# A change to a kernel

A Trainium2 kernel in raw Bass. Each change is traced through the code before it is run; then its result is given, and at the end why.

## The inputs

From the reference program:

~~~python
kernel_name = 'mk_hybrid_d1_jaxref_r8_f5af06'
~~~

The reference program's inputs, by name, type and shape:

~~~text
L0_attn_a_x: float32 [8, 512, 128]
L0_attn_a_norm_w: float32 [128]
L0_attn_a_Wq: float32 [128, 128]
L0_attn_a_Wk: float32 [128, 128]
L0_attn_a_Wv: float32 [128, 128]
L0_attn_a_Wqf: float32 [8, 16]
L0_attn_a_Wkf: float32 [8, 16]
L0_attn_a_Wout: float32 [256, 128]
L0_attn_b_xk: float32 [4, 128, 128]
L0_attn_b_xv: float32 [4, 128, 128]
L0_attn_b_time_decay: float32 [128, 1]
L0_attn_b_time_first: float32 [128, 1]
L0_attn_b_time_mix_k: float32 [1, 1, 128]
L0_attn_b_time_mix_v: float32 [1, 1, 128]
L0_attn_b_time_mix_r: float32 [1, 1, 128]
L0_attn_b_Wk: float32 [128, 128]
L0_attn_b_Wv: float32 [128, 128]
L0_attn_b_Wr: float32 [128, 128]
L0_attn_b_Wo: float32 [128, 128]
L0_ffn_router_w: float32 [128, 8]
L0_ffn_router_b: float32 [8]
L0_ffn_w1: float32 [8, 128, 1024]
L0_ffn_w2: float32 [8, 512, 128]
~~~

## The kernel

This version passes the check below. Parts that the changes do not touch are left out, as marked.

~~~python
import concourse.bass as bass
from concourse import mybir
from contextlib import ExitStack
F32 = mybir.dt.float32
BF16 = mybir.dt.bfloat16
I32 = mybir.dt.int32
U32 = mybir.dt.uint32
ALU = mybir.AluOpType
ACT = mybir.ActivationFunctionType
AX = mybir.AxisListType
P = 128
B = 8
T = 512
TPB = T // P
NT = B * TPB
H = 16
HD = P // H
FEAT = 16
WIN = 64
NW = T // WIN
NP = H // 2
PARTS = 3
ROWS = 6 * HD
BIAS = 2 * ROWS
SROWS = BIAS + 2 * PARTS
NEG = -1.0e30
# ... lines 27 to 32 stand in the diff
EPS_LIN = 1e-6
EPS_RWKV = 1e-8
K_CLAMP = 60.0
PRODUCTS = [(0, 0), (0, 1), (0, 2), (1, 0), (1, 1), (2, 0)]
class Chain:
    def __init__(self, engine, sem):
        self.engine, self.sem, self.base, self.n = engine, sem, 0, 0
    def at(self, base):
        self.base, self.n = base, 0
    def link(self, ins):
        self.n += 1
        ins.then_inc(self.sem, 1)
        self.engine.wait_ge(self.sem, self.base + self.n)
def layernorm_stats(nc, ch, x, stats, mv):
# ... lines 47 to 49 left out
    for t in range(NT):
        last = nc.vector.bn_aggr(mv[:, t, :], stats[:, t, :])
    return last
def build(nc, x_in, norm_w, Wq, Wk, Wv, Wqf, Wkf, Wout, xk_in, xv_in, time_decay, time_first,
          mix_k, mix_v, mix_r, Wk_b, Wv_b, Wr_b, Wo_b, router_w, router_b, w1, w2, out):
    x_tiles = x_in.rearrange("b (t p) d -> p (b t) d", p=P)
    out_tiles = out.rearrange("b (t p) d -> p (b t) d", p=P)
# ... lines 57 to 64 stand in the diff
        X = sb("X", [P, NT, P])
        ident = sb("ident", [P, P])
        identb = sb("identb", [P, P], BF16)
        mv = sb("mv", [P, NT, 2])
        rstd = sb("rstd", [P, NT])
        stats = sb("stats", [P, NT, 6])
        half = sb("half", [P, NT])
        slot_idx = sb("slot_idx", [P, NT], U32)
        expert = sb("expert", [1, SLOTS], I32)
        pmax = sb("pmax", [P, NT])
        build_prep(nc, x_tiles, norm_w, Wq, Wk, Wv, Wqf, Wkf, X, ident, identb, mv, rstd, stats, half,
                   parts_dram, v_dram)
# ... lines 77 to 96 stand in the diff
    NL = 4 * len(LIN)
    NU = NL + 4
    LOADS = 6 * len(PRODUCTS) + 1
    with ExitStack() as ctx:
        def sb(name, shape, dt=F32):
            return ctx.enter_context(nc.sbuf_tensor(name, shape, dt))
        def sem(name):
            return ctx.enter_context(nc.semaphore(name))
        def both(name):
            return [sem(name + "_even"), sem(name + "_odd")]
        sc = ctx.enter_context(nc.psum_tensor("scores", [P, 2, 1024], F32))
        acc = ctx.enter_context(nc.psum_tensor("acc", [P, 2, 2, T], F32))
# ... lines 109 to 122 left out
        loaded, nm_stored, nm_loaded = both("loaded"), both("negmax_stored"), both("negmax_loaded")
        vpad_s = both("vpad_ready")
        zero_s, const_s, pch, vch = sem("zeroed"), sem("consts"), sem("pool_steps"), sem("dve_steps")
        masked_s = sem("lin_masked")
        sp_go, pool_go, pe_go = sem("sp_goes"), sem("pool_goes"), sem("pe_goes")
        mjob, tjob, ujob = sem("max_scores"), sem("max_transposed"), sem("scores_ready")
        maxed, split_s, exped, pv_s = sem("max_done"), sem("negmax_ready"), sem("weights_ready"), sem("unit_summed")
        norm_s = (sem("lin_normalised"), sem("win_normalised"))
        block = ctx.enter_context(nc.Block())
        @block.sync
        def _(sp):
            sp.wait_ge(zero_s, 1)
            with sp.Fori(0, B // 2) as i:
                for u in range(2):
                    b = i * 2 + u
                    sp.wait_ge(pv_s, b * NU)
                    sp.sem_inc(sp_go, 1)
                    sp.wait_ge(vpad_s[u], i * 4)
                    sp.sem_inc(sp_go, 1)
                    for hh in range(2):
                        for c, (kp, qp) in enumerate(PRODUCTS):
                            lo = hh * ROWS + c * HD
                            for dst, which, part in ((qs[u][lo:lo + HD, hh, :, :], 0, qp),
                                                     (ks[u][lo:lo + HD, :, WIN:], 1, kp),
                                                     (k2s[u][lo:lo + HD, :, :], 2, kp)):
                                sp.dma_start(dst, parts_dram[which, bass.ds(b, 1), part, 64 * hh:64 * hh + 64, :]
                                             .rearrange("b (h d) t -> (b d) h t", d=HD)).then_inc(loaded[u], 16)
                    sp.dma_start(v[u][:], v_dram[bass.ds(b, 1)].rearrange("b p w n -> p (b w) n")).then_inc(loaded[u], 16)
        @block.gpsimd
        def _(pool):
# ... lines 153 to 157 left out
            pool.sem_inc(zero_s, 1)
# ... lines 159 to 177 left out
            with pool.Fori(0, B // 2) as i:
                for u in range(2):
                    pool.wait_ge(loaded[u], i * (16 * LOADS) + 16 * LOADS)
# ... lines 181 to 249 left out
        def _(pe):
            pe.wait_ge(const_s, 5)
            pe.sem_inc(pv_s, NU)
            def lin_scores(u, j, slot, a):
                p = j + 4 * a
                for kc, col in LIN[slot]:
                    for hh in range(2):
                        at = T * hh + col
                        mm = nc.tensor.matmul(sc[:, a, at:at + T - P * kc], k2s[u][:, p, P * kc:P * kc + P],
                                              qs[u][0:BIAS, hh, p, P * kc:], start=True, stop=True)
                return mm
            def win_scores(u, j, a):
                p = j + 4 * a
                for f in range(2):
# ... lines 264 to 266 left out
                    for w in range(4 * f, 4 * f + 4):
                        mm = nc.tensor.matmul(sc[:, a, P * w:P * w + P], ks[u][:, p, WIN * w:WIN * w + P],
# ... lines 269 to 271 left out
            def sums(u, n):
# ... lines 273 to 279 left out
                for x, (w, col, width, at) in enumerate(todo):
                    for which in range(2):
                        for a in range(2):
                            for hh in range(2):
                                g = a + 2 * hh
                                lhsT = ones[:, j, :] if which else vpad[u][:, w, g, j, :]
                                mm = nc.tensor.matmul(acc[32 * g:32 * g + 32, k, which, col:col + width], lhsT,
# ... lines 287 to 290 left out
            with pe.Fori(0, B // 2) as i:
                for u in range(2):
                    b = i * 2 + u
                    pe.wait_ge(loaded[u], i * (16 * LOADS) + 16 * LOADS)
                    pe.wait_ge(exped, i * (4 * NU) + 2 * u * NU)
                    for m in range(NP):
                        if m >= 2:
                            pe.wait_ge(maxed, i * (2 * NP) + u * NP + m - 1)
                        for f in range(2):
# ... lines 300 to 302 left out
                            for w in range(4 * f, 4 * f + 4):
                                for hh in range(2):
                                    mm = nc.tensor.matmul(sc[WIN * hh:WIN * hh + WIN, m % 2, P * w:P * w + P],
# ... lines 306 to 308 left out
                        mm.then_inc(mjob, 1)
                    pe.wait_ge(maxed, i * (2 * NP) + u * NP + NP)
                    pe.sem_inc(pe_go, 1)
                    nc.tensor.transpose(sc[0:NP * NW, 1, 0:P], mx[:, u, :, :].rearrange("p m w -> p (m w)"), ident[:])\
                        .then_inc(tjob, 1)
                    for n in range(NU + 1):
# ... lines 315 to 326 left out
                        if n >= 1:
# ... lines 328 to 334 left out
                                pe.wait_ge(masked_s, i * (4 * NL) + 2 * u * NL + 2 * m + 2)
                            else:
                                pe.wait_ge(exped, i * (4 * NU) + 2 * u * NU + 2 * m + 2)
                            mm = sums(u, m)
                            mm.then_inc(pv_s, 1)
# ... lines 340 to 357 stand in the diff
            for b in range(B):
                if b >= 2:
                    pe.wait_ge(add_s, b - 1)
                for t in range(TPB):
                    for k in range(2):
                        mm = nc.tensor.matmul(ps[:, b % 2, P * t:P * t + P], Y[:, b, k, P * t:P * t + P], wo[:, k, :],
                                              start=k == 0, stop=k == 1)
# ... lines 365 to 371 stand in the diff
                nc.vector.tensor_tensor(x, ps[:, b % 2, :], x, ALU.add).then_inc(add_s, 1)
def norm_scale(nc, pool, ch, mv, rstd, half):
    ch.link(nc.gpsimd.tensor_scalar(rstd[:], mv[:, :, 1], EPS_LN, None, ALU.add))
    return nc.gpsimd.tensor_tensor(rstd[:], rstd[:], half[:], ALU.pow)
def build_route(nc, name, X, xn, ident, mv, rstd, stats, half, router_w, router_b, slot_idx, expert, pmax,
                xs_dram, weights):
    with ExitStack() as ctx:
        def sb(n, shape, dt=F32):
            return ctx.enter_context(nc.sbuf_tensor(f"{name}_{n}", shape, dt))
        def sem(n):
            return ctx.enter_context(nc.semaphore(f"{name}_{n}"))
        trp = ctx.enter_context(nc.psum_tensor(f"{name}_trp", [P, 2, T], F32))
        logit_ps = ctx.enter_context(nc.psum_tensor(f"{name}_logit_ps", [P, NT, E], F32))
        cnt_ps = ctx.enter_context(nc.psum_tensor(f"{name}_cnt_ps", [P, 2, 512], F32))
        xT = sb("xT", [P, 2, T])
# ... lines 387 to 392 left out
        before, oneb = sb("before", [P, P], BF16), sb("oneb", [P, P], BF16)
        ones = sb("ones", [P, E * NT])
        tot, cum, place = (sb(n, [P, E, NT]) for n in ("tot", "cum", "place"))
        count, tiles, end, off = (sb(n, [P, E]) for n in ("count", "tiles", "end", "off"))
        steps = sb("steps", [P, NT])
        slotno = sb("slotno", [1, SLOTS])
        ended, past = sb("ended", [1, SLOTS, E]), sb("past", [1, SLOTS])
        slotf = sb("slotf", [P, NT])
# ... lines 401 to 406 stand in the diff
        block = ctx.enter_context(nc.Block())
        @block.sync
        def _(sp):
            sp.dma_start(rw[:], router_w).then_inc(r_in, 16)
            sp.dma_start(rb[:], router_b.partition_broadcast(P)).then_inc(r_in, 16)
# ... lines 412 to 418 stand in the diff
        def _(pool):
            ch = Chain(pool, pch)
            ch.link(nc.gpsimd.memset(before[:], 1.0))
            nc.gpsimd.affine_select(out=before[:], in_=before[:], compare_op=ALU.is_gt, fill=0.0, base=0,
                                    pattern=[[1, P]], channel_multiplier=-1).then_inc(const_s, 1)
            nc.gpsimd.memset(oneb[:], 1.0).then_inc(const_s, 1)
            nc.gpsimd.memset(ones[:], 1.0).then_inc(const_s, 1)
            nc.gpsimd.iota(weight[:], [[-1, E]], base=E, channel_multiplier=0,
                           allow_small_or_imprecise_dtypes=True).then_inc(const_s, 1)
            nc.gpsimd.iota(steps[:], [[P, NT]], base=0, channel_multiplier=0,
                           allow_small_or_imprecise_dtypes=True).then_inc(const_s, 1)
            ch.link(nc.gpsimd.iota(slotno[:], [[1, SLOTS]], base=0, channel_multiplier=0,
# ... lines 431 to 436 stand in the diff
                                             in_=xn[:, t, :], in_offset=None).then_inc(sorted_s, 16)
            pool.wait_ge(sorted_s, 16 * NT)
        @block.scalar
        def _(act):
            for b in range(B):
                act.wait_ge(tr_s, b + 1)
                if b >= 2:
                    act.wait_ge(logit_s, b - 1)
                nc.scalar.activation(xT[:, b % 2, :], trp[:, b % 2, :], ACT.Copy).then_inc(xT_s, 1)
            act.wait_ge(shift_s, 1)
            nc.scalar.activation(ex[:], ex[:], ACT.Exp).then_inc(exp_s, 1)
        @block.tensor
        def _(pe):
            pe.wait_ge(r_in, 32)
            for b in range(B + 1):
                if b < B:
                    pe.wait_ge(xn_s, b + 1)
# ... lines 454 to 460 stand in the diff
                    for t in range(TPB):
                        mm = nc.tensor.matmul(logit_ps[:, TPB * (b - 1) + t, :], xT[:, (b - 1) % 2, P * t:P * t + P],
                                              rw[:], start=True, stop=True)
                    mm.then_inc(logit_s, 1)
            pe.wait_ge(hot_s, 1)
            pe.wait_ge(const_s, 2)
            h = hotb[:].rearrange("p e t -> p (e t)")
            nc.tensor.matmul(cnt_ps[:, 0, 0:E * NT], before[:], h, start=True, stop=True).then_inc(cnt_s, 1)
            nc.tensor.matmul(cnt_ps[:, 1, 0:E * NT], oneb[:], h, start=True, stop=True).then_inc(cnt_s, 1)
        @block.vector
        def _(dve):
            V = nc.vector
            ch = Chain(dve, vch)
            layernorm_stats(nc, ch, X, stats, mv).then_inc(stat_s, 1)
# ... lines 475 to 481 stand in the diff
            dve.wait_ge(const_s, 5)
            wide = [P, NT, E]
            ch.link(V.tensor_tensor(logit[:], logit_ps[:], rb[:].unsqueeze(1).broadcast_to(wide), ALU.add))
            ch.link(V.tensor_reduce(best[:], logit[:], AX.X, ALU.max))
            top = best[:].unsqueeze(2).broadcast_to(wide)
            V.tensor_tensor(ex[:], logit[:], top, ALU.subtract).then_inc(shift_s, 1)
            ch.link(V.tensor_tensor(eq[:], logit[:], top, ALU.is_equal))
            ch.link(V.tensor_tensor(cand[:], eq[:], weight[:].unsqueeze(1).broadcast_to(wide), ALU.mult))
            ch.link(V.tensor_reduce(total[:], cand[:], AX.X, ALU.max))
            ch.link(V.tensor_tensor(hot[:].rearrange("p e t -> p t e"), cand[:], total[:].unsqueeze(2).broadcast_to(wide),
                                    ALU.is_equal))
            V.tensor_copy(hotb[:], hot[:]).then_inc(hot_s, 1)
# ... lines 494 to 499 stand in the diff
                                         tot[:].rearrange("p e t -> p (e t)"), 0.0, ALU.mult, ALU.add))
            ch.link(V.tensor_reduce(count[:], tot[:], AX.X, ALU.add))
            ch.link(V.tensor_tensor(place[:], count[:].unsqueeze(2).broadcast_to([P, E, NT]),
                                    steps[:].unsqueeze(1).broadcast_to([P, E, NT]), ALU.is_gt))
            ch.link(V.tensor_reduce(tiles[:], place[:], AX.X, ALU.add))
# ... lines 505 to 514 left out
            ch.link(V.tensor_reduce(slotf[:], place[:].rearrange("p e t -> p t e"), AX.X, ALU.add))
            V.tensor_copy(slot_idx[:], slotf[:]).then_inc(slot_s, 1)
            dve.wait_ge(pch, 2)
            ch.link(V.tensor_tensor(ended[:], slotno[:].unsqueeze(2).broadcast_to([1, SLOTS, E]),
                                    end[0:1, :].unsqueeze(1).broadcast_to([1, SLOTS, E]), ALU.is_ge))
# ... lines 520 to 636 stand in the diff
        def sb(n, shape, dt=F32):
            return ctx.enter_context(nc.sbuf_tensor(f"rwkv_{n}", shape, dt))
        def sem(n):
            return ctx.enter_context(nc.semaphore(f"rwkv_{n}"))
        ps = ctx.enter_context(nc.psum_tensor("rwkv_ps", [P, 2, 3, T], F32))
        ops = ctx.enter_context(nc.psum_tensor("rwkv_out", [P, 2, T], F32))
# ... lines 643 to 649 left out
        xT = sb("xT", [P, B, 1 + T])
# ... lines 651 to 653 left out
        w_in, tr_s, wT_s, w_s, stat_s, scale_s, xn_s, xtr_s, xT_s = (sem(n) for n in (
            "loaded", "w_transposed", "wT_ready", "w_ready", "stats_done", "scales_done", "xn_ready", "x_transposed",
            "xT_ready"))
        k_s, v_s, r_s, kmin_s, kc_s, er_s, o_s, out_s, add_s, pch, vch, ach, lam_s = (sem(n) for n in (
            "k_psum", "v_psum", "r_psum", "k_clamped", "k_exp", "r_exp", "o_ready", "out_psum", "added", "pool_steps",
            "dve_steps", "act_steps", "lam_ready"))
        block = ctx.enter_context(nc.Block())
        @block.sync
        def _(sp):
            for k, w in enumerate((Wk_b, Wv_b, Wr_b, Wo_b)):
                sp.dma_start(wraw[:, k, :], w).then_inc(w_in, 16)
            for k, m in enumerate((mix_k, mix_v, mix_r)):
                sp.dma_start(mix[:, k:k + 1], m.rearrange("a b c -> c (a b)")).then_inc(w_in, 16)
            sp.dma_start(td[:], time_decay).then_inc(w_in, 16)
            sp.dma_start(tf[:], time_first).then_inc(w_in, 16)
        @block.gpsimd
        def _(pool):
            ch = Chain(pool, pch)
            pool.wait_ge(stat_s, 1)
            norm_scale(nc, pool, ch, mv, rstd, half).then_inc(scale_s, 1)
        @block.scalar
        def _(act):
            ch = Chain(act, ach)
            act.wait_ge(w_in, 16 * 9)
            ch.link(nc.scalar.activation(etd[:], td[:], ACT.Exp))
            nc.scalar.activation(etf[:], tf[:], ACT.Exp).then_inc(lam_s, 1)
            nc.scalar.activation(lam[:], etd[:], ACT.Exp, scale=-1.0).then_inc(lam_s, 1)
            for b in range(B):
                act.wait_ge(xtr_s, b + 1)
                nc.scalar.activation(xT[:, b, 1:], ops[:, b % 2, :], ACT.Copy).then_inc(xT_s, 1)
            with act.Fori(0, B // 2) as i:
                for u in range(2):
                    b = i * 2 + u
                    act.wait_ge(kmin_s, b + 1)
                    act.wait_ge(o_s, i * 2)
                    nc.scalar.activation(kc[:, u, :], kmin[:, u, :], ACT.Exp).then_inc(kc_s, 1)
                    act.wait_ge(r_s, b + 1)
                    nc.scalar.activation(er[:, u, :], ps[:, u, 2, :], ACT.Exp, scale=-1.0).then_inc(er_s, 1)
        @block.tensor
        def _(pe):
            pe.wait_ge(w_in, 16 * 9)
            for k in range(4):
                tr = nc.tensor.transpose(ps[:, 0, 0, P * k:P * k + P], wraw[:, k, :], ident[:])
            tr.then_inc(tr_s, 1)
            for b in range(B):
                pe.wait_ge(xn_s, b + 1)
# ... lines 700 to 706 stand in the diff
            with pe.Fori(0, B // 2) as i:
                for u in range(2):
                    b = i * 2 + u
                    pe.wait_ge(o_s, i * 2)
# ... lines 711 to 716 left out
                    pe.wait_ge(add_s, i * 2)
                    for t in range(TPB):
                        mm = nc.tensor.matmul(ops[:, u, P * t:P * t + P], o[:, u, P * t:P * t + P], wT[:, 3, :],
                                              start=True, stop=True)
                    mm.then_inc(out_s, 1)
        @block.vector
        def _(dve):
            V = nc.vector
            ch = Chain(dve, vch)
            V.memset(xT[:, :, 0], 0.0)
            V.memset(sk[:, :, 0], 0.0)
            V.memset(sv[:, :, 0], 0.0)
            V.memset(onew[:], 1.0)
            layernorm_stats(nc, ch, X, stats, mv).then_inc(stat_s, 1)
# ... lines 731 to 737 stand in the diff
            dve.wait_ge(tr_s, 1)
            ch.link(V.tensor_copy(wT[:].rearrange("p k n -> p (k n)"), ps[:, 0, 0, :]))
            for k in range(3):
                V.tensor_scalar(wcur[:, k, :], wT[:, k, :], mix[:, k:k + 1], None, ALU.mult)
                w = V.tensor_scalar(wold[:, k, :], wT[:, k, :], old[:, k:k + 1], None, ALU.mult)
# ... lines 743 to 745 left out
            first = ch.n
            per = 8
            with dve.Fori(0, B // 2) as i:
                ch.at(i * (2 * per) + first)
                for u in range(2):
# ... lines 751 to 765 left out
                    dve.wait_ge(out_s, i * 2)
                    V.tensor_tensor(o[:, u, :], num[:], rd[:], ALU.mult).then_inc(o_s, 1)
                    dve.wait_ge(out_s, b + 1)
                    x = X[:, bass.ds(b * TPB, TPB), :].rearrange("p t d -> p (t d)")
                    V.tensor_tensor(x, ops[:, u, :], x, ALU.add).then_inc(add_s, 1)
                    assert ch.n - n0 == per
def build_prep(nc, x_tiles, norm_w, Wq, Wk, Wv, Wqf, Wkf, X, ident, identb, mv, rstd, stats, half,
               parts_dram, v_dram):
    with ExitStack() as ctx:
        def sb(name, shape, dt=F32):
            return ctx.enter_context(nc.sbuf_tensor(name, shape, dt))
        def sem(name):
            return ctx.enter_context(nc.semaphore(name))
        ps = ctx.enter_context(nc.psum_tensor("prep_ps", [P, 8, 512], F32))
# ... lines 780 to 783 left out
        same = sb("same", [P, P])
# ... lines 785 to 795 left out
        x_in_s, w_in_s = sem("x_loaded"), sem("w_loaded")
        const_s, pch, vch = sem("consts"), sem("pool_steps"), sem("dve_steps")
        stat_s, scale_s = sem("stats_done"), sem("scales_done")
        feat_ps, feat_s = sem("feat_psum"), sem("feat_done")
        hn_s, hnT_s, hT_s = sem("hn_ready"), sem("hnT_psum"), sem("hT_ready")
        q_s, k_s, kT_s, k2_s, v_s = (sem("q_psum"), sem("k_psum"), sem("kT_ready"), sem("k2_psum"),
                                     sem("v_psum"))
        part1_s, split_s, vs_s = sem("first_part"), sem("split_done"), sem("v_ready")
        stored = [sem("stored_even"), sem("stored_odd")]
        block = ctx.enter_context(nc.Block())
        @block.sync
        def _(sp):
            for q in range(4):
                sp.dma_start(X[:, 8 * q:8 * q + 8, :], x_tiles[:, 8 * q:8 * q + 8, :]).then_inc(x_in_s, 16)
            for dst, src in ((wq, Wq), (wk, Wk), (wv, Wv)):
                sp.dma_start(dst[:], src).then_inc(w_in_s, 16)
            sp.dma_start(nw[:], norm_w.rearrange("(p a) -> p a", a=1)).then_inc(w_in_s, 16)
            with nc.allow_non_contiguous_dma("128 numbers"):
                sp.dma_start(wqfT[:], Wqf.rearrange("d f -> f d")).then_inc(w_in_s, 16)
                sp.dma_start(wkfT[:], Wkf.rearrange("d f -> f d")).then_inc(w_in_s, 16)
            with sp.Fori(0, B // 2) as i:
                for u in range(2):
                    b = i * 2 + u
                    sp.wait_ge(split_s, i * 6 + 3 * u + 3)
                    for n in range(3):
                        sp.dma_start(parts_dram[n, bass.ds(b, 1)].rearrange("b c p t -> p (b c) t"), parts[:, u, n])\
                            .then_inc(stored[u], 16)
                    sp.wait_ge(vs_s, i * 4 + 2 * u + 2)
                    sp.dma_start(v_dram[bass.ds(b, 1)].rearrange("b p w n -> p (b w) n"), vs[:, u]).then_inc(stored[u], 16)
            for u in range(2):
                sp.wait_ge(stored[u], 16 * 4 * B // 2)
        @block.gpsimd
        def _(pool):
# ... lines 829 to 833 left out
            nc.gpsimd.affine_select(out=ident[:], in_=ident[:], compare_op=ALU.not_equal, fill=1.0,
                                    base=0, pattern=[[-1, P]], channel_multiplier=1)
# ... lines 836 to 854 left out
        def _(act):
            with act.Fori(0, B // 2) as i:
                for u in range(2):
                    act.wait_ge(hnT_s, i * 2 + u + 1)
                    nc.scalar.activation(hT[:, u, WIN:], ps[:, 0, :], ACT.Copy).then_inc(hT_s, 1)
                    act.wait_ge(k_s, i * 2 + u + 1)
                    nc.scalar.activation(kT[:, u, :], ps[:, 2, :], ACT.Copy).then_inc(kT_s, 1)
                    act.wait_ge(stored[u], i * (16 * 4))
                    act.wait_ge(q_s, i * 2 + u + 1)
                    nc.scalar.activation(parts[:, u, 0, 0, :], ps[:, 1, :], ACT.Copy).then_inc(part1_s, 1)
                    nc.scalar.activation(parts[:, u, 1, 0, :], ps[:, 2, :], ACT.Copy).then_inc(part1_s, 1)
                    act.wait_ge(k2_s, i * 2 + u + 1)
                    nc.scalar.activation(parts[:, u, 2, 0, :], ps[:, 3, :], ACT.Copy).then_inc(part1_s, 1)
                    for q in range(2):
                        act.wait_ge(v_s, i * 4 + 2 * u + q + 1)
                        nc.scalar.activation(vs[:, u, 4 * q:4 * q + 4, :], ps[:, 4 + q, :], ACT.Copy).then_inc(vs_s, 1)
# ... lines 871 to 931 left out
def kernel(**inputs):
# ... lines 933 to 938 left out
    for name in _INS:
        a = _np.ascontiguousarray(inputs[name])
        arrays[f"in_{name}_dram"] = a
        args.append(nc.dram_tensor(f"in_{name}_dram", a.shape, _mybir.dt.from_np(a.dtype), kind="ExternalInput").ap())
# ... lines 943 to 946 left out
~~~

## The check

Each version is built for the chip and then run in the instruction-level simulator with its race detector on. The run must end, and the outputs must be finite and agree with the reference within bounds. A version can fail by a data race, a semaphore race, a deadlock, NaN or inf, wrong values, a read of memory that it has not written, or a refusal by the build. The simulator fills memory that was never written with NaN and refuses most reads of bytes that still belong to an earlier tile.

## Change 1, to the kernel above

~~~diff
--- before.py
+++ after.py
@@ -27,6 +27,7 @@
 E = 8
 FFN = 512
 KF = FFN // P
+ROW = P + 4
 SLOTS = NT + E - 1
 EPS_LN = 1e-5
 EPS_RMS = 1e-6
@@ -57,8 +58,8 @@
     parts_dram = nc.dram_tensor("parts_dram", (3, B, PARTS, P, T), BF16).ap()
     v_dram = nc.dram_tensor("v_dram", (B, P, NW, P), F32).ap()
     negmax_dram = nc.dram_tensor("negmax_dram", (B, 2, PARTS, NP * NW, WIN), BF16).ap()
-    xs_dram = nc.dram_tensor("xs_dram", (SLOTS * P, P), F32).ap()
-    ys_dram = nc.dram_tensor("ys_dram", (SLOTS * P, P), F32).ap()
+    xs_dram = {name: nc.dram_tensor(f"{name}_xs_dram", (SLOTS * P, ROW), F32).ap() for name in ("ffn1", "ffn2")}
+    y_dram = nc.dram_tensor("y_dram", ((NT + 1) * P, P), F32).ap()
     with ExitStack() as ctx:
         def sb(name, shape, dt=F32):
             return ctx.enter_context(nc.sbuf_tensor(name, shape, dt))
@@ -77,20 +78,21 @@
         with nc.sbuf_tensor("Y", [P, B, 2, T], F32) as Y:
             build_attention(nc, ident, identb, Y, parts_dram, v_dram, negmax_dram)
             build_outproj(nc, X, Y, Wout, xs_dram)
-        w1s = sb("w1s", [P, E, 2 * FFN])
+        w1s = sb("w1s", [P, E, 2, FFN])
         w2s = sb("w2s", [P, E, KF, P])
-        xn = sb("xn", [P, NT, P])
+        xn = sb("xn", [P, NT, ROW])
+        yg = sb("yg", [P, NT, P])
         first = (w1, w2, w1s, w2s)
         for name in ("ffn1", "ffn2"):
             build_route(nc, name, X, xn, ident, mv, rstd, stats, half, router_w, router_b, slot_idx, expert, pmax,
-                        xs_dram, first)
-            build_experts(nc, name, ident, w1s, w2s, expert, xs_dram, ys_dram)
+                        xs_dram[name], first)
+            build_experts(nc, name, ident, w1s, w2s, expert, xs_dram[name], y_dram)
             if name == "ffn1":
-                build_combine(nc, name, X, xn, slot_idx, pmax, ys_dram, None)
+                build_combine(nc, name, X, yg, y_dram, None)
                 build_rwkv(nc, X, xn, ident, mv, rstd, stats, half, time_decay, time_first, mix_k, mix_v, mix_r,
                            Wk_b, Wv_b, Wr_b, Wo_b)
             else:
-                build_combine(nc, name, X, xn, slot_idx, pmax, ys_dram, out_tiles)
+                build_combine(nc, name, X, yg, y_dram, out_tiles)
             first = None
 def build_attention(nc, ident, identb, Y, parts_dram, v_dram, negmax_dram):
     LIN = [[(0, 0)], [(1, 0)], [(2, 0), (3, 2 * P)]]
@@ -340,18 +342,24 @@
 def build_outproj(nc, X, Y, Wout, xs_dram):
     with ExitStack() as ctx:
         wo = ctx.enter_context(nc.sbuf_tensor("wo", [P, 2, P], F32))
-        zero = ctx.enter_context(nc.sbuf_tensor("zero", [P, P], F32))
+        empty = ctx.enter_context(nc.sbuf_tensor("empty", [P, ROW], F32))
         ps = ctx.enter_context(nc.psum_tensor("out_ps", [P, 2, T], F32))
-        w_in, zero_s, cleared, out_s, add_s = (ctx.enter_context(nc.semaphore(n)) for n in (
-            "wout_loaded", "zero_tile", "slots_cleared", "out_psum", "out_added"))
+        w_in, memset_s, zero_s, cleared, out_s, add_s = (ctx.enter_context(nc.semaphore(n)) for n in (
+            "wout_loaded", "empty_zeroed", "empty_tile", "slots_cleared", "out_psum", "out_added"))
         block = ctx.enter_context(nc.Block())
+        @block.gpsimd
+        def _(pool):
+            nc.gpsimd.memset(empty[:], 0.0).then_inc(memset_s, 1)
+            pool.wait_ge(memset_s, 1)
+            nc.gpsimd.iota(empty[:, P:P + 1].bitcast(U32), [[0, 1]], base=NT * P, channel_multiplier=1).then_inc(zero_s, 1)
         @block.sync
         def _(sp):
             sp.dma_start(wo[:], Wout.rearrange("(k p) n -> p k n", k=2)).then_inc(w_in, 16)
             sp.wait_ge(zero_s, 1)
-            sp.dma_start(xs_dram.rearrange("(s p) d -> p s d", p=P),
-                         zero[:].unsqueeze(1).broadcast_to([P, SLOTS, P])).then_inc(cleared, 16)
-            sp.wait_ge(cleared, 16)
+            for xs in xs_dram.values():
+                sp.dma_start(xs.rearrange("(s p) d -> p s d", p=P),
+                             empty[:].unsqueeze(1).broadcast_to([P, SLOTS, ROW])).then_inc(cleared, 16)
+            sp.wait_ge(cleared, 32)
         @block.tensor
         def _(pe):
             pe.wait_ge(w_in, 16)
@@ -365,7 +373,6 @@
                 mm.then_inc(out_s, 1)
         @block.vector
         def _(dve):
-            nc.vector.memset(zero[:], 0.0).then_inc(zero_s, 1)
             for b in range(B):
                 dve.wait_ge(out_s, b + 1)
                 x = X[:, TPB * b:TPB * b + TPB, :].rearrange("p t d -> p (t d)")
@@ -401,6 +408,7 @@
         r_in, w_in, stat_s, scale_s, xn_s, tr_s, xT_s, logit_s = (sem(n) for n in (
             "router_loaded", "weights_loaded", "stats_done", "scales_done", "xn_ready", "xn_transposed", "xT_ready",
             "logits_ready"))
+        fill_s = sem("rows_filled")
         const_s, pch, vch, shift_s, exp_s, hot_s, cnt_s, slot_s, sorted_s = (sem(n) for n in (
             "consts", "pool_steps", "dve_steps", "logits_shifted", "exp_done", "hot_ready", "counts_ready",
             "slots_ready", "sorted"))
@@ -412,7 +420,7 @@
             if weights:
                 w1, w2, w1s, w2s = weights
                 for e in range(E):
-                    sp.dma_start(w1s[:, e, :], w1[e]).then_inc(w_in, 16)
+                    sp.dma_start(w1s[:, e, :, :].rearrange("p a n -> p (a n)"), w1[e]).then_inc(w_in, 16)
                     sp.dma_start(w2s[:, e, :, :], w2[e].rearrange("(k p) n -> p k n", p=P)).then_inc(w_in, 16)
                 sp.wait_ge(w_in, 32 * E)
         @block.gpsimd
@@ -431,6 +439,9 @@
                                    allow_small_or_imprecise_dtypes=True))
             pool.wait_ge(stat_s, 1)
             norm_scale(nc, pool, ch, mv, rstd, half).then_inc(scale_s, 1)
+            nc.gpsimd.iota(xn[:, :, P].bitcast(U32), [[P, NT]], base=0, channel_multiplier=1).then_inc(fill_s, 1)
+            nc.gpsimd.memset(xn[:, :, P + 2:], 0.0).then_inc(fill_s, 1)
+            pool.wait_ge(fill_s, 2)
             pool.wait_ge(slot_s, 1)
             for t in range(NT):
                 nc.gpsimd.indirect_dma_start(out=xs_dram, out_offset=bass.IndirectOffsetOnAxis(ap=slot_idx[:, t:t + 1], axis=0),
@@ -454,7 +465,7 @@
                     if b >= 2:
                         pe.wait_ge(xT_s, b - 1)
                     for t in range(TPB):
-                        tr = nc.tensor.transpose(trp[:, b % 2, P * t:P * t + P], xn[:, TPB * b + t, :], ident[:])
+                        tr = nc.tensor.transpose(trp[:, b % 2, P * t:P * t + P], xn[:, TPB * b + t, 0:P], ident[:])
                     tr.then_inc(tr_s, 1)
                 if b:
                     pe.wait_ge(xT_s, b)
@@ -475,7 +486,7 @@
             dve.wait_ge(scale_s, 1)
             for b in range(B):
                 for t in range(TPB * b, TPB * b + TPB):
-                    k = V.tensor_scalar(xn[:, t, :], X[:, t, :], mv[:, t, 0:1], rstd[:, t:t + 1], ALU.subtract, ALU.mult)
+                    k = V.tensor_scalar(xn[:, t, 0:P], X[:, t, :], mv[:, t, 0:1], rstd[:, t:t + 1], ALU.subtract, ALU.mult)
                 k.then_inc(xn_s, 1)
             dve.wait_ge(logit_s, B)
             dve.wait_ge(r_in, 32)
@@ -494,6 +505,7 @@
             dve.wait_ge(exp_s, 1)
             ch.link(V.tensor_reduce(total[:], ex[:], AX.X, ALU.add))
             ch.link(V.reciprocal(pmax[:], total[:]))
+            ch.link(V.tensor_copy(xn[:, :, P + 1], pmax[:]))
             dve.wait_ge(cnt_s, 2)
             ch.link(V.tensor_copy(tot[:].rearrange("p e t -> p (e t)"), cnt_ps[:, 1, 0:E * NT]))
             ch.link(V.tensor_tensor_scan(cum[:].rearrange("p e t -> p (e t)"), ones[:],
@@ -520,117 +532,163 @@
             ch.link(V.tensor_reduce(past[:], ended[:], AX.X, ALU.add))
             ch.link(V.tensor_scalar(past[:], past[:], float(E - 1), None, ALU.min))
             ch.link(V.tensor_copy(expert[:], past[:]))
-def build_experts(nc, name, ident, w1s, w2s, expert, xs_dram, ys_dram):
-    R = 3
+def build_experts(nc, name, ident, w1s, w2s, expert, xs_dram, y_dram):
+    R = 4
     with ExitStack() as ctx:
         def sb(n, shape, dt=F32):
             return ctx.enter_context(nc.sbuf_tensor(f"{name}_{n}", shape, dt))
         def sem(n):
             return ctx.enter_context(nc.semaphore(f"{name}_{n}"))
-        up = ctx.enter_context(nc.psum_tensor(f"{name}_up", [P, R, 2, FFN], F32))
+        up = ctx.enter_context(nc.psum_tensor(f"{name}_up", [P, 2, 2, FFN], F32))
         hid_ps = ctx.enter_context(nc.psum_tensor(f"{name}_hid_ps", [P, KF, P], F32))
-        xT_ps = ctx.enter_context(nc.psum_tensor(f"{name}_xT_ps", [P, P], F32))
-        xt, xT = sb("xt", [P, R, P]), sb("xTs", [P, R, P])
+        xT_ps = ctx.enter_context(nc.psum_tensor(f"{name}_xT_ps", [P, 512], F32))
+        y_ps = ctx.enter_context(nc.psum_tensor(f"{name}_y_ps", [P, 2, 512], F32))
+        xt, xT = sb("xt", [P, R, ROW]), sb("xTs", [P, R, P])
         sa, hg, hgT, yo = sb("sa", [P, R, FFN]), sb("hg", [P, R, FFN]), sb("hgT", [P, R, KF, P]), sb("yo", [P, R, P])
         loaded = [sem(f"tile_loaded{u}") for u in range(R)]
         stored = [sem(f"tile_stored{u}") for u in range(R)]
-        tr_s, xT_s, a_s, g_s, silu_s, hg_s, hgtr_s, hgT_s, y_s, yo_s, pe_go = (sem(n) for n in (
+        tr_s, xT_s, a_s, g_s, silu_s, hg_s, hgtr_s, hgT_s, y_s, yo_s, pe_go, pool_go = (sem(n) for n in (
             "x_transposed", "xT_ready", "a_psum", "g_psum", "silu_done", "hidden_ready", "hidden_transposed",
-            "hiddenT_ready", "y_psum", "y_ready", "pe_goes"))
+            "hiddenT_ready", "y_psum", "y_ready", "pe_goes", "pool_goes"))
         block = ctx.enter_context(nc.Block())
         xs_v = xs_dram.rearrange("(s p) d -> s p d", p=P)
-        ys_v = ys_dram.rearrange("(s p) d -> s p d", p=P)
+        def steps(engine, step):
+            for i in (0, 1):
+                for u in range(R):
+                    step(i, u)
+            with engine.Fori(2, (SLOTS + 1) // R - 1) as i:
+                for u in range(R):
+                    step(i, u)
+            for u in range(R):
+                step((SLOTS + 1) // R - 1, u)
+        def has(s, lo, hi=SLOTS):
+            return not isinstance(s, int) or lo <= s < hi
         @block.sync
         def _(sp):
-            with sp.Fori(0, SLOTS // R) as i:
-                for u in range(R):
-                    s = i * R + u
-                    sp.wait_ge(tr_s, i * R)
+            def load(i, u):
+                s = i * R + u
+                if has(s, 0):
+                    if has(s, R):
+                        sp.wait_ge(stored[u], i * 16)
                     sp.dma_start(xt[:, u, :], xs_v[bass.ds(s, 1)].rearrange("a p d -> p (a d)")).then_inc(loaded[u], 16)
+            steps(sp, load)
+        @block.gpsimd
+        def _(pool):
+            def store(i, u):
+                s = i * R + u
+                if has(s, 0):
+                    pool.wait_ge(yo_s, s + 1)
+                    pool.sem_inc(pool_go, 1)
+                    nc.gpsimd.indirect_dma_start(
+                        out=y_dram, out_offset=bass.IndirectOffsetOnAxis(ap=xt[:, u, P:P + 1].bitcast(U32), axis=0),
+                        in_=yo[:, u, :], in_offset=None).then_inc(stored[u], 16)
+            steps(pool, store)
+            for u in range(R):
+                pool.wait_ge(stored[u], 16 * ((SLOTS - 1 - u) // R + 1))
         @block.scalar
         def _(act):
-            with act.Fori(0, SLOTS // R) as i:
-                for u in range(R):
-                    s = i * R + u
+            def step(i, u):
+                s, v = i * R + u, (u - 1) % R
+                if has(s, 0):
                     act.wait_ge(a_s, s + 1)
-                    act.wait_ge(hg_s, i * R)
-                    nc.scalar.activation(sa[:, u, :], up[:, u, 0, :], ACT.Silu).then_inc(silu_s, 1)
-                    act.wait_ge(hgtr_s, s + 1)
-                    act.wait_ge(y_s, i * R)
-                    nc.scalar.activation(hgT[:, u], hid_ps[:], ACT.Copy).then_inc(hgT_s, 1)
-                    act.wait_ge(yo_s, s + 1)
-                    act.dma_start(ys_v[bass.ds(s, 1)].rearrange("a p d -> p (a d)"), yo[:, u, :]).then_inc(stored[u], 16)
-            for u in range(R):
-                act.wait_ge(stored[u], 16 * SLOTS // R)
+                    if has(s, R):
+                        act.wait_ge(hg_s, s - R + 1)
+                    nc.scalar.activation(sa[:, u, :], up[:, u % 2, 0, :], ACT.Silu).then_inc(silu_s, 1)
+                if has(s, 1, SLOTS + 1):
+                    act.wait_ge(hgtr_s, s)
+                    if has(s, R + 1, SLOTS + 1):
+                        act.wait_ge(y_s, s - R)
+                    nc.scalar.activation(hgT[:, v], hid_ps[:], ACT.Copy).then_inc(hgT_s, 1)
+            steps(act, step)
         @block.vector
         def _(dve):
-            with dve.Fori(0, SLOTS // R) as i:
-                for u in range(R):
-                    s = i * R + u
-                    dve.wait_ge(tr_s, s + 1)
-                    dve.wait_ge(g_s, i * R)
-                    nc.vector.tensor_copy(xT[:, u, :], xT_ps[:]).then_inc(xT_s, 1)
+            def step(i, u):
+                s, v, n = i * R + u, (u - 1) % R, (u + 1) % R
+                if has(s, 0):
+                    dve.wait_ge(g_s, s + 1)
                     dve.wait_ge(silu_s, s + 1)
-                    dve.wait_ge(g_s, s + 1)
-                    dve.wait_ge(hgtr_s, i * R)
-                    nc.vector.tensor_tensor(hg[:, u, :], up[:, u, 1, :], sa[:, u, :], ALU.mult).then_inc(hg_s, 1)
-                    dve.wait_ge(y_s, s + 1)
-                    dve.wait_ge(stored[u], i * 16)
-                    nc.vector.tensor_copy(yo[:, u, :], up[:, u, 0, 0:P]).then_inc(yo_s, 1)
+                    if has(s, R):
+                        dve.wait_ge(hgtr_s, s - R + 1)
+                    nc.vector.tensor_tensor(hg[:, u, :], up[:, u % 2, 1, :], sa[:, u, :], ALU.mult).then_inc(hg_s, 1)
+                if has(s, 0, SLOTS - 1):
+                    dve.wait_ge(tr_s, s + 2)
+                    if has(s, R - 1, SLOTS - 1):
+                        dve.wait_ge(g_s, s - R + 2)
+                    nc.vector.tensor_copy(xT[:, n, :], xT_ps[:, 0:P]).then_inc(xT_s, 1)
+                if has(s, 1, SLOTS + 1):
+                    dve.wait_ge(y_s, s)
+                    if has(s, R + 1, SLOTS + 1):
+                        dve.wait_ge(stored[v], (i - 1) * 16 if u == 0 else i * 16)
+                    nc.vector.tensor_scalar(yo[:, v, :], y_ps[:, v % 2, 0:P], xt[:, v, P + 1:P + 2], None, ALU.mult)\
+                        .then_inc(yo_s, 1)
+            dve.wait_ge(tr_s, 1)
+            nc.vector.tensor_copy(xT[:, 0, :], xT_ps[:, 0:P]).then_inc(xT_s, 1)
+            steps(dve, step)
         @block.tensor
         def _(pe):
-            with pe.Fori(0, SLOTS // R) as i:
-                for u in range(R):
-                    s = i * R + u
-                    e = pe.value_load(expert[0:1, bass.ds(s, 1)], min_val=0, max_val=E - 1)
-                    pe.wait_ge(xT_s, s)
-                    pe.wait_ge(loaded[u], i * 16 + 16)
-                    pe.sem_inc(pe_go, 1)
-                    nc.tensor.transpose(xT_ps[:], xt[:, u, :], ident[:]).then_inc(tr_s, 1)
+            def transpose_x(u):
+                return nc.tensor.transpose(xT_ps[:, 0:P], xt[:, u, 0:P], ident[:])
+            def weights(w, s, lo):
+                e = pe.value_load(expert[0:1, bass.ds(s, 1)], min_val=0, max_val=E - 1)
+                return [w[:, bass.ds(e, 1)].rearrange("p a k n -> p (a k) n")[:, k, :] for k in lo]
+            def step(i, u):
+                s, v, n = i * R + u, (u - 1) % R, (u + 1) % R
+                if has(s, 0):
+                    wa, wg = weights(w1s, s, (0, 1))
                     pe.wait_ge(xT_s, s + 1)
-                    pe.wait_ge(yo_s, i * R)
-                    pe.sem_inc(pe_go, 1)
-                    nc.tensor.matmul(up[:, u, 0, :], xT[:, u, :], w1s[:, bass.ds(e, 1), 0:FFN].rearrange("p a n -> p (a n)"),
-                                     start=True, stop=True).then_inc(a_s, 1)
-                    nc.tensor.matmul(up[:, u, 1, :], xT[:, u, :], w1s[:, bass.ds(e, 1), FFN:].rearrange("p a n -> p (a n)"),
-                                     start=True, stop=True).then_inc(g_s, 1)
-                    pe.wait_ge(hg_s, s + 1)
-                    pe.wait_ge(hgT_s, s)
+                    if has(s, 2):
+                        pe.wait_ge(hg_s, s - 1)
+                        pe.sem_inc(pe_go, 1)
+                    nc.tensor.matmul(up[:, u % 2, 0, :], xT[:, u, :], wa, start=True, stop=True).then_inc(a_s, 1)
+                if has(s, 1, SLOTS + 1):
+                    pe.wait_ge(hg_s, s)
+                    if has(s, 2, SLOTS + 1):
+                        pe.wait_ge(hgT_s, s - 1)
                     pe.sem_inc(pe_go, 1)
                     for k in range(KF):
-                        tr = nc.tensor.transpose(hid_ps[:, k, :], hg[:, u, P * k:P * k + P], ident[:])
+                        tr = nc.tensor.transpose(hid_ps[:, k, :], hg[:, v, P * k:P * k + P], ident[:])
                     tr.then_inc(hgtr_s, 1)
-                    pe.wait_ge(hgT_s, s + 1)
+                if has(s, 0):
+                    nc.tensor.matmul(up[:, u % 2, 1, :], xT[:, u, :], wg, start=True, stop=True).then_inc(g_s, 1)
+                if has(s, 0, SLOTS - 1):
+                    pe.wait_ge(loaded[n], (i + (u == R - 1)) * 16 + 16)
+                    pe.wait_ge(xT_s, s + 1)
+                    pe.sem_inc(pe_go, 1)
+                    transpose_x(n).then_inc(tr_s, 1)
+                if has(s, 1, SLOTS + 1):
+                    wd = weights(w2s, s - 1, range(KF))
+                    pe.wait_ge(hgT_s, s)
+                    if has(s, 3, SLOTS + 1):
+                        pe.wait_ge(yo_s, s - 2)
                     pe.sem_inc(pe_go, 1)
                     for k in range(KF):
-                        mm = nc.tensor.matmul(up[:, u, 0, 0:P], hgT[:, u, k, :],
-                                              w2s[:, bass.ds(e, 1), k, :].rearrange("p a n -> p (a n)"),
-                                              start=k == 0, stop=k == KF - 1)
+                        mm = nc.tensor.matmul(y_ps[:, v % 2, 0:P], hgT[:, v, k, :], wd[k], start=k == 0, stop=k == KF - 1)
                     mm.then_inc(y_s, 1)
-def build_combine(nc, name, X, yg, slot_idx, pmax, ys_dram, out_tiles):
+            pe.wait_ge(loaded[0], 16)
+            transpose_x(0).then_inc(tr_s, 1)
+            steps(pe, step)
+def build_combine(nc, name, X, yg, y_dram, out_tiles):
+    Q = 8
     with ExitStack() as ctx:
-        got, add_s, out_s = (ctx.enter_context(nc.semaphore(f"{name}_{n}")) for n in ("gathered", "added", "out_stored"))
+        got = [ctx.enter_context(nc.semaphore(f"{name}_gathered{q}")) for q in range(NT // Q)]
+        add_s, out_s = (ctx.enter_context(nc.semaphore(f"{name}_{n}")) for n in ("added", "out_stored"))
         block = ctx.enter_context(nc.Block())
-        @block.gpsimd
-        def _(pool):
-            for t in range(NT):
-                nc.gpsimd.indirect_dma_start(out=yg[:, t, :], out_offset=None, in_=ys_dram,
-                                             in_offset=bass.IndirectOffsetOnAxis(ap=slot_idx[:, t:t + 1], axis=0))\
-                    .then_inc(got, 16)
+        @block.sync
+        def _(sp):
+            for q in range(NT // Q):
+                sp.dma_start(yg[:, Q * q:Q * q + Q, :],
+                             y_dram[Q * P * q:Q * P * (q + 1), :].rearrange("(t p) d -> p t d", p=P)).then_inc(got[q], 16)
+            if out_tiles is not None:
+                for q in range(NT // Q):
+                    sp.wait_ge(add_s, q + 1)
+                    sp.dma_start(out_tiles[:, Q * q:Q * q + Q, :], X[:, Q * q:Q * q + Q, :]).then_inc(out_s, 16)
+                sp.wait_ge(out_s, 16 * (NT // Q))
         @block.vector
         def _(dve):
-            dve.wait_ge(got, 16 * NT)
-            for t in range(NT):
-                k = nc.vector.scalar_tensor_tensor(X[:, t, :], yg[:, t, :], pmax[:, t:t + 1], X[:, t, :], ALU.mult, ALU.add)
-                if t % 8 == 7:
-                    k.then_inc(add_s, 1)
-        @block.sync
-        def _(sp):
-            if out_tiles is not None:
-                for q in range(NT // 8):
-                    sp.wait_ge(add_s, q + 1)
-                    sp.dma_start(out_tiles[:, 8 * q:8 * q + 8, :], X[:, 8 * q:8 * q + 8, :]).then_inc(out_s, 16)
-                sp.wait_ge(out_s, 16 * (NT // 8))
+            for q in range(NT // Q):
+                dve.wait_ge(got[q], 16)
+                x = X[:, Q * q:Q * q + Q, :]
+                nc.vector.tensor_tensor(x, x, yg[:, Q * q:Q * q + Q, :], ALU.add).then_inc(add_s, 1)
 def build_rwkv(nc, X, xn, ident, mv, rstd, stats, half, time_decay, time_first, mix_k, mix_v, mix_r,
                Wk_b, Wv_b, Wr_b, Wo_b):
     with ExitStack() as ctx:
@@ -700,7 +758,7 @@
                 if b >= 2:
                     pe.wait_ge(xT_s, b - 1)
                 for t in range(TPB):
-                    tr = nc.tensor.transpose(ops[:, b % 2, P * t:P * t + P], xn[:, TPB * b + t, :], ident[:])
+                    tr = nc.tensor.transpose(ops[:, b % 2, P * t:P * t + P], xn[:, TPB * b + t, 0:P], ident[:])
                 tr.then_inc(xtr_s, 1)
             pe.wait_ge(w_s, 1)
             pe.wait_ge(xT_s, B)
@@ -731,7 +789,7 @@
             dve.wait_ge(scale_s, 1)
             for b in range(B):
                 for t in range(TPB * b, TPB * b + TPB):
-                    k = V.tensor_scalar(xn[:, t, :], X[:, t, :], mv[:, t, 0:1], rstd[:, t:t + 1], ALU.subtract, ALU.mult)
+                    k = V.tensor_scalar(xn[:, t, 0:P], X[:, t, :], mv[:, t, 0:1], rstd[:, t:t + 1], ALU.subtract, ALU.mult)
                 k.then_inc(xn_s, 1)
             dve.wait_ge(w_in, 16 * 9)
             ch.link(V.tensor_scalar(old[:], mix[:], -1.0, 1.0, ALU.mult, ALU.add))
~~~

### Trace

1. Hunks in order.
   - `ROW = P + 4` = 132.
   - Two `xs_dram` tensors of 4992 x 132 are made, and one `y_dram` of 33*128 = 4224 rows.
   - `w1s` becomes [P,8,2,512], `xn` widens to [P,32,132], and `yg` is added.
   - `build_outproj`: the clearing tile `empty` moves to the Pool engine, and two clears count on `cleared`.
   - `build_route`: column P of `xn` holds a token number, P+1 holds `pmax`, P+2.. hold zeros; `fill_s` is added.
   - `build_experts`: pipelined with R = 4, new PSUM layout, scatter by `xt[:, u, P:P+1]`.
   - `build_combine`: plain loads and one add per quarter.
   - `build_rwkv`: `xn` slices become 0:P.

2. Clearing. The Pool memsets `empty`, waits `memset_s` 1, writes column 128 as uint32 4096+p, and increments `zero_s`. SP waits for that before both DMAs, and `cleared` must reach 32, their sum. The removed DVE memset loses only its `zero_s` increment, which the iota now supplies. Row s*128+p therefore starts as zeros with index 4096+p, below 4224.

3. Route writes. The iota on `xn[:, :, P]` gives 128t+p, the token's row in `(t p)` order. The memset covers 130..131, DVE writes 0..127, and `V.tensor_copy(xn[:, :, P + 1], pmax[:])` writes 129, so all 132 columns have a writer. Could a scatter leave before column 129 lands? The copy is a chain link waited on before later DVE work. `slot_s` comes after it and the Pool waits `slot_s`, plus `fill_s` 2 for its own two writes. The four column groups are disjoint bytes. The `pch` wait of 2 is unaffected, because the new Pool instructions count on `fill_s`.

4. Second route: stale rows? `ffn2` has its own cleared `xs_dram`, so no token index from `ffn1` remains in an unused slot. `xn` columns 0:P are rewritten in the rwkv and route code with the new slices, and the transposes read 0:P.

5. PSUM in the experts: `up` is 2*2*2048 bytes = 4 banks, `hid_ps` 1, `xT_ps` 1, `y_ps` 2, which totals exactly 8. Each named half is a whole bank.
   SBUF: the listed persistent tensors are near 98 KiB and the expert tiles near 30 KiB, well under 208. The rwkv tensor list is partly left out; the growth there is 16384 + 512 bytes.

6. Loop coverage. SLOTS = 39. `steps` gives i = 0, 1 static, `Fori(2, 9)` with s = 8..35, then i = 9 with s = 36..39. Inside the loop every `has` is true, and s ≤ 35 satisfies each bound. At s = 39 only the drain clauses for tile 38 run. Final Pool waits are 160, 160, 160, 144: tiles 0..36, 1..37, 2..38 and 3..35 by slot, so 10, 10, 10, 9 stores.

7. Start-up. PE transposes tile 0 after `loaded[0]` 16; DVE copies it (`xT_s` 1). At s=0, PE does a, g, then transpose 1 after `loaded[1]` and `xT_s` 1. ACT does silu 0. DVE does hg 0, then xT 1 on `tr_s` 2. At s=1, PE waits `xT_s` 2, does a(1), waits `hg_s` 1, transposes hidden 0, does g(1), transposes tile 2, waits `hgT_s` 1, and does y(0). ACT's hgT 0 follows silu 1, which needs only a(1). DVE's yo 0 waits `y_s` 1. No wait points forward.

8. Middle, s=9 (i=2, u=1).
   - PE waits `hg_s` 8 before overwriting `up[1]`: tile 7 is done, its silu included.
   - Hidden waits `hg_s` 9 and `hgT_s` 8.
   - `loaded[2]` 48 is tile 10, the third on slot 2.
   - Y waits `yo_s` 7, tile 6, which shares `y_ps[0]` with tile 8.
   - DVE's `hgtr_s` 6 frees hg slot 1 from tile 5, and `g_s` 7 frees xT slot 2 from tile 6.
   - DVE's `stored[0]` 32 covers tiles 0 and 4 before tile 8 overwrites yo slot 0.
   At s=8, `(i - 1) * 16` = 16 covers tile 3 for tile 7. At u=3, `(i + (u == R - 1))` gives the next round.
   The load of tile s+1 waits for store s-3, whose y came in PE step s-2. No cycle arises.

9. Can a load overwrite `xt` while it is read? `stored[u]` rises after the scatter has used its indices. That scatter waited `yo_s`, after the DVE scalar read and the transpose. The Trainium skill's DMA page says the full count of 16 means all data landed; every such wait is a multiple of 16, with one slot's DMA in flight per semaphore.

10. Operands. `tensor_scalar` reads one PSUM tensor and a [P,1] fp32 SBUF scalar, and writes SBUF. GPSIMD touches SBUF only. `weights` picks expert e and half or k as before. Whether 24 static plus 8 loop `value_load`s strain registers depends on unseen allocation; nothing printed shows a limit.

11. Scatter destinations. Within one DMA, real rows have distinct tokens and empty rows distinct 4096+p, so no index repeats. Across DMAs, could tiles 37 and 38 both be empty? There are 4992-4096 = 896 spare rows, so several tiles share dump rows. Store 38 waits `yo_s` 39 but not store 37, so their writes to rows 4096.. have no semaphore between them, and the Trainium skill's DMA page says a shared queue does not order them. Those rows are never read: combine loads rows 0..4095 only, and both writers carry zero (pmax column 0). Values are safe. Whether the detector flags it rests on how it records indirect destinations; the route's 32 unordered scatters also share a tensor, though with distinct rows, so they do not settle it.

12. Combine. Each token row was written once; the Pool waits for all stores before its block ends. `got[q]` is one DMA per semaphore. DVE adds a quarter, `add_s` reaches 4, and `out_s` waits 64. Quarter q covers t = 8q..8q+7 on both sides, matching X.

13. Weighing. Pipeline counts, banks, indices and first writes all close. The riskiest new access is the scatter through `xt[:, u, P:P+1]`. Its real rows are closed by the unique token index and `pool.wait_ge(stored[u], ...)`. The shared dump rows leave a possible DRAM race report, with no effect on values. The forecast is a pass, with that race as the main alternative.

Verdict before the run: it passes the check (chance of passing: 69 in 100).

### Result

The version failed with a data race.

~~~text
RaceCondition: Single-core race (core 0)
WRITE(y_dram) without proper synchronization with prior op WRITE(y_dram) that updates ffn1_tile_stored0 to 160, but this WRITE only waited on ffn1_tile_stored0 >= 144. Both are SDMA packets (numbered per (queue, engine) ring, over the whole run, in the order their producers registered them): prior is packet #68 on SWDGE queue 0 (qPoolDynamic) engine 6; current is packet #69 on SWDGE queue 0 (qPoolDynamic) engine 6: same ring (engine 6), but no packet from #68 up to (not including) #69 carries DMB or WB, and a bit on the later packet itself orders nothing before it. Remedy: DMB or WB on the ear [cut]
Prior Instruction I-4262 :  PL DMACopy out=[dt.float32@y_dram_set:[[128, 4224], [1, 128]]] in=[dt.float32@ffn1_yo_set:[[512, 128], [1, 128]], dt.uint32@ffn1_xt_set+128:[[528, 128], [1, 1]], R[Pool_last_index_4260]] queue=qPoolDynamic mode=Copy oob_is_err=True cce_op=AluOpType.bypass single_packet=False ant_dge_precooked=False  update:S[ffn1_tile_stored0]+=16
Current Instruction I-4267 :  PL DMACopy out=[dt.float32@y_dram_set:[[128, 4224], [1, 128]]] in=[dt.float32@ffn1_yo_set+128:[[512, 128], [1, 128]], dt.uint32@ffn1_xt_set+260:[[528, 128], [1, 1]], R[Pool_last_index_4265]] queue=qPoolDynamic mode=Copy oob_is_err=True cce_op=AluOpType.bypass single_packet=False ant_dge_precooked=False  update:S[ffn1_tile_stored1]+=16
~~~

## Trying a fix

Step 11 found it: stores 36 (`ffn1_tile_stored0` to 160) and 37 both write dump rows from `base=NT * P`; store 37 has only 144, tile 32's count, behind it. The message's remedy is cut. Every slot needs its own 128 dump rows, which keeps the scatters unordered.

~~~diff
--- before.py
+++ after.py
@@ -60,5 +60,5 @@
     negmax_dram = nc.dram_tensor("negmax_dram", (B, 2, PARTS, NP * NW, WIN), BF16).ap()
     xs_dram = {name: nc.dram_tensor(f"{name}_xs_dram", (SLOTS * P, ROW), F32).ap() for name in ("ffn1", "ffn2")}
-    y_dram = nc.dram_tensor("y_dram", ((NT + 1) * P, P), F32).ap()
+    y_dram = nc.dram_tensor("y_dram", ((NT + SLOTS) * P, P), F32).ap()
     with ExitStack() as ctx:
         def sb(name, shape, dt=F32):
@@ -343,5 +343,5 @@
     with ExitStack() as ctx:
         wo = ctx.enter_context(nc.sbuf_tensor("wo", [P, 2, P], F32))
-        empty = ctx.enter_context(nc.sbuf_tensor("empty", [P, ROW], F32))
+        empty = ctx.enter_context(nc.sbuf_tensor("empty", [P, SLOTS, ROW], F32))
         ps = ctx.enter_context(nc.psum_tensor("out_ps", [P, 2, T], F32))
         w_in, memset_s, zero_s, cleared, out_s, add_s = (ctx.enter_context(nc.semaphore(n)) for n in (
@@ -352,5 +352,5 @@
             nc.gpsimd.memset(empty[:], 0.0).then_inc(memset_s, 1)
             pool.wait_ge(memset_s, 1)
-            nc.gpsimd.iota(empty[:, P:P + 1].bitcast(U32), [[0, 1]], base=NT * P, channel_multiplier=1).then_inc(zero_s, 1)
+            nc.gpsimd.iota(empty[:, :, P].bitcast(U32), [[P, SLOTS]], base=NT * P, channel_multiplier=1).then_inc(zero_s, 1)
         @block.sync
         def _(sp):
@@ -359,5 +359,5 @@
             for xs in xs_dram.values():
                 sp.dma_start(xs.rearrange("(s p) d -> p s d", p=P),
-                             empty[:].unsqueeze(1).broadcast_to([P, SLOTS, ROW])).then_inc(cleared, 16)
+                             empty[:]).then_inc(cleared, 16)
             sp.wait_ge(cleared, 32)
         @block.tensor
~~~

Slot s, partition p now gets index 4096 + 128s + p, at most 9087, below the 9088 rows of `y_dram`. Empty rows of different tiles, and token rows, are then all distinct. `empty` takes 20592 bytes per partition beside the 32 KiB of `Y`, so space is ample. The strided iota has the same form as the one on `xn`. What remains is a fault later than store 37, in the combine, rwkv or `ffn2`, which the stopped run never reached. Chance of passing: 88 in 100.

The patched version stopped with an error in the simulator.

~~~text
RuntimeError: Attempt to update semaphore #121 ffn2_pool_goes but uncleared and last updated by stored_odd
~~~

### A second try, on top of the first

The first race is gone; the run reached `ffn2`, where a fault it hid shows. Number 121 was `stored_odd`, the last of 22 semaphores in `build_prep`, so its first was 100, and 100 to 255 gives 156. Counting on: attention 25, outproj 6, route 18, experts 20, combine 6, rwkv 22, route 18 and experts 20 make `ffn2_pool_goes` the 157th. It likely got the first freed number, still holding its old count. The change had added 15: `memset_s`, two `fill_s`, four for `R = 4`, two `pool_go`, six in `got`. The last combine takes six more, so seven must go. Two halves in the combine save four; `zero_s` and the Pool's chain can count what `memset_s` and both `fill_s` counted. The pipeline keeps all its semaphores.

~~~diff
--- before.py
+++ after.py
@@ -345,16 +345,16 @@
         empty = ctx.enter_context(nc.sbuf_tensor("empty", [P, SLOTS, ROW], F32))
         ps = ctx.enter_context(nc.psum_tensor("out_ps", [P, 2, T], F32))
-        w_in, memset_s, zero_s, cleared, out_s, add_s = (ctx.enter_context(nc.semaphore(n)) for n in (
-            "wout_loaded", "empty_zeroed", "empty_tile", "slots_cleared", "out_psum", "out_added"))
+        w_in, zero_s, cleared, out_s, add_s = (ctx.enter_context(nc.semaphore(n)) for n in (
+            "wout_loaded", "empty_tile", "slots_cleared", "out_psum", "out_added"))
         block = ctx.enter_context(nc.Block())
         @block.gpsimd
         def _(pool):
-            nc.gpsimd.memset(empty[:], 0.0).then_inc(memset_s, 1)
-            pool.wait_ge(memset_s, 1)
+            nc.gpsimd.memset(empty[:], 0.0).then_inc(zero_s, 1)
+            pool.wait_ge(zero_s, 1)
             nc.gpsimd.iota(empty[:, :, P].bitcast(U32), [[P, SLOTS]], base=NT * P, channel_multiplier=1).then_inc(zero_s, 1)
         @block.sync
         def _(sp):
             sp.dma_start(wo[:], Wout.rearrange("(k p) n -> p k n", k=2)).then_inc(w_in, 16)
-            sp.wait_ge(zero_s, 1)
+            sp.wait_ge(zero_s, 2)
             for xs in xs_dram.values():
                 sp.dma_start(xs.rearrange("(s p) d -> p s d", p=P),
@@ -409,5 +409,4 @@
             "router_loaded", "weights_loaded", "stats_done", "scales_done", "xn_ready", "xn_transposed", "xT_ready",
             "logits_ready"))
-        fill_s = sem("rows_filled")
         const_s, pch, vch, shift_s, exp_s, hot_s, cnt_s, slot_s, sorted_s = (sem(n) for n in (
             "consts", "pool_steps", "dve_steps", "logits_shifted", "exp_done", "hot_ready", "counts_ready",
@@ -440,7 +439,6 @@
             pool.wait_ge(stat_s, 1)
             norm_scale(nc, pool, ch, mv, rstd, half).then_inc(scale_s, 1)
-            nc.gpsimd.iota(xn[:, :, P].bitcast(U32), [[P, NT]], base=0, channel_multiplier=1).then_inc(fill_s, 1)
-            nc.gpsimd.memset(xn[:, :, P + 2:], 0.0).then_inc(fill_s, 1)
-            pool.wait_ge(fill_s, 2)
+            ch.link(nc.gpsimd.iota(xn[:, :, P].bitcast(U32), [[P, NT]], base=0, channel_multiplier=1))
+            ch.link(nc.gpsimd.memset(xn[:, :, P + 2:], 0.0))
             pool.wait_ge(slot_s, 1)
             for t in range(NT):
@@ -669,5 +667,5 @@
             steps(pe, step)
 def build_combine(nc, name, X, yg, y_dram, out_tiles):
-    Q = 8
+    Q = 16
     with ExitStack() as ctx:
         got = [ctx.enter_context(nc.semaphore(f"{name}_gathered{q}")) for q in range(NT // Q)]
~~~

The total falls from 163 to 156, which exactly fits numbers 100 to 255, so none is handed out twice. The chain's fourth and fifth `pch` counts come after the two that the DVE waits for. `zero_s` at 2 covers both Pool writes, and the combine's waits follow `Q`. The risks are the lack of any margin, should something unprinted take a number, and a fault in the rest of `ffn2` or the last combine, which has not yet run. Chance of passing: 87 in 100.

The patched version passed the check.

The pass confirms that 128 dump rows per slot end the race and that, with seven semaphores fewer, no stale number is met; it was not run on a chip. The count of 156 assumes no semaphore in left-out lines, and that the numbers run from 100 to 255 is inferred from the message and the limit of 256. Own dump rows were not strictly needed: a wait of each store for the earlier ones on the same rows would also have ended the race, at the price of ordering the scatters. Both faults are cured, but the combine gives up quarters for halves, and no number is spare. `out_s` of the `ffn1` combine, never used, could go too. No run tested the chained fills alone.

## Why change 1 failed

Two rules decide the case. By the check, two writes to the same DRAM bytes need an order, whatever they carry. Before the change each tile went to its own rows of `ys_dram`, so stores of different tiles never met. The pair reported here would do no harm on a chip (not run): unused rows carry zero input and zero scale, and `build_combine` loads rows 0 to 4095 only.

By the second run's message, a semaphore whose number still holds an earlier owner's count must be cleared before it is updated. As the message and the count suggest, leaving a `with` block here frees the number but does not clear its count, so the semaphores of all phases add up although few are alive together. By the same count the first kernel took 148 of the 156 numbers, so each had one owner. The change passed that total inside `ffn2`.

The trace in hindsight. Step 11 reached the place and then let it go. It wrote "Values are safe", which holds, and left the detector open, though the check lists a data race as a failure by itself. Its pair, tiles 37 and 38, was not the reported one.

The step also said that the route's scatters "do not settle it". That holds for equal rows, but they do show something: 32 unordered scatters into one tensor pass, so the detector does not flag whole tensors, and equal row indices were the thing to fear. The 896 spare rows in 39 tiles made neighbouring unused tiles probable. Step 13 then ranked this below a pass.

No step counted semaphores. Step 5 totals PSUM and SBUF, but the change also created more semaphores in phases that are built twice, and that was the second fault. The patched version leaves that total with no margin.

Step 10 miscounts: `value_load` is called 11 + 11 = 22 times in the static steps, not 24; nothing turns on it.

To carry over. When a scatter sends padding rows to a shared dump area, check that indices are distinct across all scatters that may be in flight together, not only within one, or that a wait orders the scatters that share rows. Dead rows and equal values do not excuse an unordered overlap under a race detector. When a change adds semaphores, total them over every phase as it is built, repeats included: a freed number that is not cleared still holds its old count.
